# A change to a kernel

A Trainium2 kernel in raw Bass. Each change is traced through the code before it is run; then its result is given, and at the end why.

## The inputs

From the reference program:

~~~python
kernel_name = 'mk_audio_tower_d1_tok_audfeat256_r4_0cbbad'
~~~

The reference program's inputs, by name, type and shape:

~~~text
x: float32 [64, 1, 10240]
L0_tok_conv0_w: float32 [128, 1, 10]
L0_tok_conv0_b: float32 [128]
L0_tok_conv1_w: float32 [128, 128, 8]
L0_tok_conv1_b: float32 [128]
L0_tok_conv2_w: float32 [128, 128, 4]
L0_tok_conv2_b: float32 [128]
L0_tok_conv3_w: float32 [128, 128, 4]
L0_tok_conv3_b: float32 [128]
L0_tok_n0_w: float32 [128]
L0_tok_n0_b: float32 [128]
L0_tok_n1_w: float32 [128]
L0_tok_n1_b: float32 [128]
L0_tok_n2_w: float32 [128]
L0_tok_n2_b: float32 [128]
L0_tok_n3_w: float32 [128]
L0_tok_n3_b: float32 [128]
L0_tok_n4_w: float32 [128]
L0_tok_n4_b: float32 [128]
L0_tok_mlp_w1: float32 [128, 512]
L0_tok_mlp_b1: float32 [512]
L0_tok_mlp_w2: float32 [512, 512]
L0_tok_mlp_b2: float32 [512]
L0_tok_mlp_w3: float32 [512, 1]
L0_tok_mlp_b3: float32 [1]
L0_attn_wq: float32 [1024, 64]
L0_attn_wkv: float32 [128, 64]
L0_attn_wo: float32 [64, 1024]
L0_attn_q_norm_w: float32 [64]
L0_attn_k_norm_w: float32 [64]
L0_ffn_gamma: float32 [64]
L0_ffn_beta: float32 [64]
L0_ffn_Wr: float32 [64, 8]
L0_ffn_br: float32 [8]
L0_ffn_W1: float32 [8, 64, 128]
L0_ffn_b1: float32 [8, 128]
L0_ffn_W2: float32 [8, 128, 64]
L0_ffn_b2: float32 [8, 64]
~~~

## The kernel

This version passes the check below. Parts that the changes do not touch are left out, as marked.

~~~python
from contextlib import ExitStack, contextmanager
import numpy as np
import concourse.bass as bass
from concourse import mybir
F32 = mybir.dt.float32
BF16 = mybir.dt.bfloat16
F32R = mybir.dt.float32r
U32 = mybir.dt.uint32
ALU = mybir.AluOpType
ACT = mybir.ActivationFunctionType
AX_X = mybir.AxisListType.X
B = 64
L = 10240
C = 128
K0, ST0, PAD0 = 10, 5, 3
T0, T1, T2, T3 = 2048, 512, 256, 128
TN = T3 // 2
DMLP = 512
NH, DH = 16, 64
E, HID = 8, 128
# ... lines 21 to 23 left out
QUADS = B // 4
KR = K0 + 1
NG = 8
GR = NG * KR
GC = T0 // NG
# ... lines 29 to 33 left out
def offsets(table):
    at, out = 0, {}
# ... lines 36 to 39 left out
def pipeline(eng, count, stages, unroll=2):
# ... lines 41 to 61 left out
        before = names[:names.index(stage)]
        for m in range(n, -1, -1):
            for s in reversed(before):
                if bank[s] == bank[stage] and 0 <= m - lag[s] < count:
                    return s, i + (m - lag[s] - lo)
            before = names
        return None
    return prev
ORDER_CONV = [
# ... lines 71 to 85 stand in the diff
    return (lambda: eng.tensor_copy(high, x),
            lambda: eng.tensor_tensor(low, x, high.bitcast(F32), ALU.subtract))
def three_passes(pe, out, wh, wl, xh, xl, start, stop):
    pe.matmul(out, wh, xh, start=start, stop=False)
    pe.matmul(out, wh, xl, start=False, stop=False)
    return pe.matmul(out, wl, xh, start=False, stop=stop)
def audio_tower(nc, A, out):
    const_at, n_const = offsets(CONSTS)
    with ExitStack() as ctx:
        def sb(name, shape, dt=F32):
            return ctx.enter_context(nc.sbuf_tensor(name, shape, dt))
        def sem(name):
            return ctx.enter_context(nc.semaphore(name))
        ps = ctx.enter_context(nc.psum_tensor("ps", [128, 8, 512], F32))
        const = sb("const", [128, n_const])
        K = {name: const[:, a:a + n] for name, (a, n) in const_at.items()}
        par = sb("par", [128, len(PARAMS)])
        P_ = {name: par[:, n:n + 1] for n, name in enumerate(PARAMS)}
        mw1 = sb("mw1", [128, DMLP])
        mw2 = sb("mw2", [128, 4, DMLP])
        mcol = sb("mcol", [128, 13])
# ... lines 107 to 116 stand in the diff
        w0h, w0l = (sb(n, [GR, NG, C], F32R) for n in ("w0h", "w0l"))
        w123h, w123l = (sb(n, [128, 16, C], F32R) for n in ("w123h", "w123l"))
        onesr = sb("onesr", [128, 128], F32R)
        wmean = sb("wmean", [128, 16])
        w0mean = sb("w0mean", [GR, NG + 1])
        w0t = sb("w0t", [128, GR])
        gram = sb("gram", [GR, GR])
        bcen = sb("bcen", [128, 3])
        epsc = sb("epsc", [128, 2])
        carrier = sb("carrier", [128, 2])
# ... lines 127 to 133 left out
        w0 = raw.enter_context(nc.sbuf_tensor("w0", [GR, NG + 1, C], F32))
        w123 = raw.enter_context(nc.sbuf_tensor("w123", [128, 16, C], F32))
# ... lines 136 to 140 left out
        with nc.Block() as block:
            @block.sync
            def _(sp):
                sp.dma_start(const[:], A["const"]).then_inc(ld_const, 16)
                sp.dma_start(par[:], A["par"]).then_inc(ld_const, 16)
                sp.dma_start(w0[:], A["w0"]).then_inc(ld_const, 16)
# ... lines 147 to 153 left out
            def _(ve):
# ... lines 155 to 158 left out
                ve.tensor_reduce(w0mean[:], w0[:], AX_X, ALU.add).then_inc(su_v, 1)
                ve.wait_ge(su_v, 3)
                ve.tensor_scalar(w0mean[:], w0mean[:], 1.0 / C, None, ALU.mult).then_inc(su_v, 1)
                ve.wait_ge(su_v, 4)
                ve.tensor_tensor(w0[:], w0[:], w0mean[:].unsqueeze(2).to_broadcast([GR, NG + 1, C]),
                                 ALU.subtract).then_inc(su_v, 1)
                ve.tensor_copy(identb[:], K["ident"]).then_inc(su_v, 1)
                ve.tensor_copy(maskb[:], K["mask"].unsqueeze(1).to_broadcast([128, 4, 128])).then_inc(su_v, 1)
                ve.wait_ge(ld_conv, 16)
                ve.tensor_reduce(wmean[:], w123[:], AX_X, ALU.add).then_inc(su_v, 1)
                ve.wait_ge(su_v, 8)
                ve.tensor_scalar(wmean[:], wmean[:], 1.0 / C, None, ALU.mult).then_inc(su_v, 1)
                ve.wait_ge(su_v, 9)
                ve.tensor_tensor(w123[:], w123[:], wmean[:].unsqueeze(2).to_broadcast([128, 16, C]),
                                 ALU.subtract).then_inc(su_v, 1)
# ... lines 174 to 178 left out
                ve.tensor_tensor(gram[:], ps[0:GR, 2, 0:GR], K["gmask"][0:GR, 0:GR], ALU.mult).then_inc(su_v, 1)
                ve.wait_ge(ld_late, 13 * 16)
                ve.scalar_tensor_tensor(out=wqk[:], in0=qkw[:, 0:DH], scalar=float(DH) ** -0.5,
                                        in1=qkw[:, DH:2 * DH], op0=ALU.mult, op1=ALU.mult).then_inc(su_v, 1)
                high, low = split(ve, w0h[:], w0l[:], w0[:, 0:NG, :])
# ... lines 184 to 186 left out
                high, low = split(ve, w123h[:], w123l[:], w123[:])
# ... lines 188 to 190 left out
                ve.tensor_copy(onesr[:], K["ones"]).then_inc(su_v, 1)
                ve.wait_ge(su_v, 19)
            @block.tensor
            def _(pe):
                pe.wait_ge(ld_const, 48)
                pe.wait_ge(su_v, 5)
                pe.transpose(ps[:, 0, 0:GR], w0[:, NG, :], K["ident"][0:GR, 0:GR]).then_inc(su_p, 1)
                pe.matmul(ps[:, 1, 0:3], K["cmat"], par[:, 0:3], start=True, stop=True).then_inc(su_p, 1)
                pe.wait_ge(su_v, 11)
                pe.matmul(ps[0:GR, 2, 0:GR], w0t[:], w0t[:], start=True, stop=True).then_inc(su_p, 1)
        raw.close()
        V = dict(carrier=carrier, ps=ps, K=K, P=P_, w0h=w0h, w0l=w0l, w123h=w123h, w123l=w123l, onesr=onesr,
# ... lines 203 to 216 left out
                def _(po):
                    po.sem_clear(range(min(numbers), max(numbers) + 1))
        with ExitStack() as tok:
            V["h3"] = tok.enter_context(nc.sbuf_tensor("h3", [128, B * T3], F32))
# ... lines 221 to 223 left out
            V["h4"] = tok.enter_context(nc.sbuf_tensor("h4", [128, B, TN], F32))
# ... lines 225 to 228 left out
def conv_phase(nc, A, V, sem):
    ps, K, P_, epsc, bcen = V["ps"], V["K"], V["P"], V["epsc"], V["bcen"]
    w0h, w0l, w123h, w123l, onesr = (V[n] for n in ("w0h", "w0l", "w123h", "w123l", "onesr"))
    gram, h3 = V["gram"], V["h3"]
    prev = previous(ORDER_CONV, PAIRS)
    with ExitStack() as ctx:
        def sb(name, shape, dt=F32):
            return ctx.enter_context(nc.sbuf_tensor(name, shape, dt))
        x8 = sb("x8", [GR, 2, 2 * GC])
        xh, xl = (sb(n, [GR, 2, 2 * GC], F32R) for n in ("x0h", "x0l"))
# ... lines 239 to 253 left out
        filled = {s: sem("cf_" + s) for s, _, _ in ORDER_CONV}
# ... lines 255 to 258 left out
        s_xh = sem("s_xh")
        s_xl = sem("s_xl")
# ... lines 261 to 281 left out
        with nc.Block() as block:
            @block.sync
            def _(sp):
                def load(i, lo):
                    if lo >= 2:
                        sp.wait_ge(s_xs, i - 1)
                    sp.dma_start(x8[:, lo % 2, :], A["x8"][bass.ds(i * GR, GR), :]).then_inc(ld_x[lo % 2], 16)
                pipeline(sp, PAIRS, [(load, 0)])
            @block.tensor
            def _(pe):
# ... lines 292 to 307 left out
                    def f(i, lo):
                        bank_free(stage, i, lo)
                        pe.wait_ge(s_xl, i + 1)
                        for q in (2 * half, 2 * half + 1):
                            for g in range(2):
                                last = three_passes(pe, ps[:, q, g * GC:(g + 1) * GC], w0h[:, 2 * q + g, :],
                                                    w0l[:, 2 * q + g, :], xh[:, lo % 2, row * GC:(row + 1) * GC],
                                                    xl[:, lo % 2, row * GC:(row + 1) * GC], True, True)
                        last.then_inc(filled[stage], 1)
                    return f
                def conv1(row):
                    stage = "conv1" + "ab"[row]
                    def f(i, lo):
                        bank_free(stage, i, lo)
                        pe.wait_ge(s_pad0[row], i + 1)
                        for t in range(8):
                            a, q = t // 4, t % 4
                            at = q * PH0 + a
# ... lines 326 to 329 left out
                def conv23(stage, hh, hl, w_at, n_out, padded):
                    def f(i, lo):
                        bank_free(stage, i, lo)
                        pe.wait_ge(padded, i + 1)
                        for t in range(4):
                            at = (t % 2) * (n_out + 1) + t // 2
# ... lines 336 to 342 left out
                    def f(i, lo):
                        bank_free("var" + s, i, lo)
                        pe.wait_ge(s_sql[s], i + 1)
                        pe.matmul(bank["var" + s][:, 0:WIDTH[s]], onesr[:], sqh[s][:], start=True, stop=False)
                        pe.matmul(bank["var" + s][:, 0:WIDTH[s]], onesr[:], sql[s][:], start=False,
                                  stop=True).then_inc(filled["var" + s], 1)
# ... lines 349 to 360 left out
                    def f(i, lo):
                        ac.wait_ge(filled[stage], i + 1)
                        if row == 1:
                            ac.wait_ge(s_h0l[f"conv0a{half}"], i + 1)
                        elif lo >= 1:
                            ac.wait_ge(s_h0l[f"conv0b{half}"], i)
                        ac.activation(h0f[:, half, :, :], ps[:, 2 * half:2 * half + 2, :], ACT.Relu, bias=P_["e0"],
                                      scale=P_["g0"]).then_inc(s_h0[stage], 1)
                    return f
                def square(s, stage):
                    def f(i, lo):
                        ac.wait_ge(filled[stage], i + 1)
                        if lo >= 1:
                            ac.wait_ge(s_sql[s], i)
                        ac.activation(sq[s][:], YB[s], ACT.Square, bias=bcen[:, BIAS[s]:BIAS[s] + 1]
                                      ).then_inc(s_sq[s], 1)
                    return f
                def rsqrt(s):
                    def f(i, lo):
                        ac.wait_ge(filled["var" + s], i + 1)
                        if lo >= 1:
                            ac.wait_ge((s_act if s == "3" else s_hl)[s], i)
                        ac.activation(rs[s][:], bank["var" + s][:, 0:WIDTH[s]], ACT.Ln, bias=epsc[:, 0:1],
                                      scale=1.0 / (C - 1)).then_inc(s_ln[s], 1)
                        ac.wait_ge(s_ln[s], i + 1)
                        ac.activation(rs[s][:], rs[s][:], ACT.Exp, scale=-0.5).then_inc(s_rs[s], 1)
# ... lines 387 to 395 left out
                    def f(i, lo):
                        ac.wait_ge(s_yn[s], i + 1)
                        ac.activation(rs[s][:], rs[s][:], ACT.Relu, bias=P_["e" + s[0]], scale=P_["g" + s[0]]
                                      ).then_inc(s_act[s], 1)
# ... lines 400 to 415 left out
            def _(ve):
# ... lines 417 to 421 left out
                def scaled(i, lo):
# ... lines 423 to 426 left out
                    high, low = split(ve, xh[:, lo % 2, :], xl[:, lo % 2, :], xs[:])
# ... lines 428 to 434 left out
                def split0(row, half):
                    stage = "conv0" + "ab"[row] + "01"[half]
                    def f(i, lo):
# ... lines 438 to 442 left out
                        high, low = split(ve, oh, ol, h0f[:, half, :, :])
# ... lines 444 to 447 left out
                def split_sq(s):
                    def f(i, lo):
                        ve.wait_ge(s_sq[s], i + 1)
                        if lo >= 1:
                            ve.wait_ge(filled["var" + s], i)
                        high, low = split(ve, sqh[s][:], sql[s][:], sq[s][:])
                        high().then_inc(s_sqh[s], 1)
                        ve.wait_ge(s_sqh[s], i + 1)
                        low().then_inc(s_sql[s], 1)
                    return f
                def norm(s):
                    def f(i, lo):
                        ve.wait_ge(s_rs[s], i + 1)
                        ve.scalar_tensor_tensor(out=rs[s][:], in0=YB[s], scalar=bcen[:, BIAS[s]:BIAS[s] + 1],
                                                in1=rs[s][:], op0=ALU.add, op1=ALU.mult).then_inc(s_yn[s], 1)
# ... lines 463 to 494 left out
            def _(po):
# ... lines 496 to 500 left out
                def pad0(row):
                    def f(i, lo):
                        po.wait_ge(s_h0l["conv0" + "ab"[row] + "0"], i + 1)
                        po.wait_ge(s_h0l["conv0" + "ab"[row] + "1"], i + 1)
                        for h in (h0h[:, row, :], h0l[:, row, :]):
                            for to, frm in ((0, 1), (PH0, 3 * PH0), (3 * PH0 - 1, PH0 - 1),
                                            (4 * PH0 - 1, 4 * PH0 - 2)):
                                last = copy_edge(h[:, to:to + 1], h[:, frm:frm + 1])
                        last.then_inc(s_pad0[row], 1)
                    return f
                def pad1(i, lo):
                    po.wait_ge(s_hl["1a"], i + 1)
                    po.wait_ge(s_hl["1b"], i + 1)
# ... lines 514 to 517 left out
                def pad2(i, lo):
                    po.wait_ge(s_hl["2"], i + 1)
# ... lines 520 to 523 left out
                stages = {"pad0a": pad0(0), "pad0b": pad0(1), "pad1": pad1, "pad2": pad2}
                pipeline(po, PAIRS, [(stages[s], lag) for s, lag in (
                    ("pad0a", 0), ("pad0b", 0), ("pad2", 2), ("pad1", 1)
                )])
def importance_phase(nc, V, sem):
    ps, K, h3, cs = V["ps"], V["K"], V["h3"], V["cs"]
    mw1, mw2, mcol = V["mw1"], V["mw2"], V["mcol"]
    NT = 4 * T3
    prev = previous(ORDER_MLP, QUADS)
# ... lines 533 to 545 stand in the diff
        with nc.Block() as block:
            @block.tensor
            def _(pe):
                def layer1(m):
                    def f(i, lo):
# ... lines 551 to 558 stand in the diff
                        p = prev(f"m2{m}", i, lo)
# ... lines 560 to 577 stand in the diff
                pipeline(pe, QUADS, [(stages[s], lag) for s, lag, _ in ORDER_MLP])
                pe.wait_ge(s_imp, 1)
                pe.matmul(ps[:, 0, 0:B], K["ones"], imp[:], start=True, stop=True).then_inc(s_tot, 1)
                pe.wait_ge(s_imp, 3)
                pe.matmul(ps[:, 1, 0:B], K["stri"], impn[:], start=True, stop=True)
                pe.matmul(ps[:, 1, B:2 * B], K["tri"], impn[:], start=True, stop=True).then_inc(s_tot, 1)
            @block.scalar
            def _(ac):
# ... lines 586 to 601 stand in the diff
                ac.preload_act_table_set("gelu_and_others")
                pipeline(ac, QUADS, [s for m in range(4) for s in ((gelu1(m), 0), (gelu2(m), 1))])
                ac.wait_ge(filled["m3"], QUADS)
# ... lines 605 to 610 stand in the diff
                ve.reciprocal(rtot[:], ps[:, 0, 0:B]).then_inc(s_imp, 1)
                ve.wait_ge(s_imp, 2)
                ve.scalar_tensor_tensor(out=impn[:], in0=imp[:], scalar=float(TN), in1=rtot[:], op0=ALU.mult,
                                        op1=ALU.mult).then_inc(s_imp, 1)
                ve.wait_ge(s_tot, 2)
                ve.tensor_copy(cs[:], ps[:, 1, 0:2 * B].rearrange("p (k b) -> p k b", k=2)).then_inc(s_cum, 1)
                ve.wait_ge(s_cum, 1)
def pool_phase(nc, V, sem):
    ps, K, P_, epsc = V["ps"], V["K"], V["P"], V["epsc"]
    h3, cs, h4, mv, rstd = V["h3"], V["cs"], V["h4"], V["mv"], V["rstd"]
    prev = previous(ORDER_POOL, PAIRS)
    with ExitStack() as ctx:
        def sb(name, shape, dt=F32):
            return ctx.enter_context(nc.sbuf_tensor(name, shape, dt))
# ... lines 625 to 628 left out
        st = sb("pst", [128, 6])
# ... lines 630 to 632 left out
        xh = sb("xh", [128, 2, C])
# ... lines 634 to 636 left out
        filled = {s: sem("pf_" + s) for s, _, _ in ORDER_POOL}
# ... lines 638 to 640 left out
        s_xh, s_h4, s_st4, s_mv, s_all = (sem("p_" + n) for n in ("xh", "h4", "st4", "mv", "all"))
        read = {"hT": s_hT, "pool": s_xh, "poolT": s_h4}
        with nc.Block() as block:
            @block.tensor
            def _(pe):
# ... lines 646 to 664 left out
                def pool_t(i, lo):
# ... lines 666 to 668 left out
                    pe.wait_ge(s_xh, i + 1)
                    pe.transpose(ps[:, 1, 0:128], xh[:, lo % 2, :], K["ident"]).then_inc(filled["poolT"], 1)
# ... lines 671 to 755 left out
def attention_phase(nc, V, sem):
    ps, K, epsc = V["ps"], V["K"], V["epsc"]
    h4, mv, rstd = V["h4"], V["mv"], V["rstd"]
    wqkv, wo, wqk, identb, maskb = V["wqkv"], V["wo"], V["wqk"], V["identb"], V["maskb"]
    T, QK = C, NH * DH
    prev = previous(ORDER_ATT, B)
    HH = NH // 2
    with ExitStack() as ctx:
        def sb(name, shape, dt=F32):
            return ctx.enter_context(nc.sbuf_tensor(name, shape, dt))
# ... lines 766 to 789 left out
        st = sb("ast", [T, 6])
        mvs = sb("amvs", [T, 2])
        lrs = sb("alrs", [T, B])
        filled = {s: sem("af_" + s) for s, _, _ in ORDER_ATT}
# ... lines 794 to 796 left out
        S = {n: sem("a_" + n) for n in names + tuple(quarters)}
# ... lines 798 to 802 left out
        with nc.Block() as block:
            @block.tensor
            def _(pe):
# ... lines 806 to 815 left out
                    def f(i, lo):
                        bank_free(stage, i, lo)
                        if lo == 0:
                            pe.wait_ge(S["zero"], 3)
                        pe.wait_ge(S["xT"], i + 1)
                        pe.matmul(bank[stage][:, 0:n], xT[:, lo % 2, :], wh[:, at:at + n], start=True, stop=False)
                        pe.matmul(bank[stage][:, 0:n], xT[:, lo % 2, :], wl[:, at:at + n], start=False,
                                  stop=True).then_inc(filled[stage], 1)
                    return f
                def q_t(h):
                    def f(i, lo):
                        bank_free(f"qt{h}", i, lo)
                        pe.wait_ge(S[f"qr{h}"], i + 1)
                        for p in range(4):
                            at = (4 * h + p) * 2 * DH
                            last = pe.transpose(bank[f"qt{h}"][:, p * T:(p + 1) * T], qr[:, at:at + 2 * DH], K["ident"])
                        last.then_inc(filled[f"qt{h}"], 1)
# ... lines 833 to 853 left out
                    def f(i, lo):
                        bank_free(f"pt{q}", i, lo)
                        pe.wait_ge(S[f"pn{q}"], i + 1)
                        for n in range(4):
                            last = pe.transpose(bank[f"pt{q}"][:, n * T:(n + 1) * T], pb[:, lo % 2, 4 * q + n, :],
                                                K["ident"])
                        last.then_inc(filled[f"pt{q}"], 1)
# ... lines 861 to 886 left out
            def _(ve):
                def layer_norm(i, lo):
# ... lines 889 to 895 left out
                    high, low = split(ve, xn[:, lo % 2, 0:DH], xn[:, lo % 2, DH:2 * DH], xf[:])
# ... lines 897 to 905 left out
                    ve.tensor_copy(xT[:, lo % 2, :], bank["xt"][:, 0:T]).then_inc(S["xT"], 1)
# ... lines 907 to 964 left out
                    def f(i, lo):
                        ve.wait_ge(S[f"ex{q}"], i + 1)
                        if lo >= 2:
                            ve.wait_ge(S[f"pn{q}"], i - 1)
                        ve.reciprocal(rc[:, lo % 2, 4 * q:4 * q + 4], sm[:, lo % 2, 4 * q:4 * q + 4]
                                      ).then_inc(S[f"rc{q}"], 1)
                    return f
                def p_copy(q):
                    def f(i, lo):
                        ve.wait_ge(filled[f"pt{q}"], i + 1)
                        if lo >= 1:
                            ve.wait_ge(filled[f"pv{q // 2}"], i)
                        ve.tensor_copy(pT[:, 4 * q:4 * q + 4, :], bank[f"pt{q}"].rearrange("p (h t) -> p h t", h=4)
                                       ).then_inc(S[f"pT{q}"], 1)
# ... lines 979 to 994 left out
                high, low = split(ve, wh[:], wl[:], wqkv[:])
# ... lines 996 to 1013 left out
            def _(ac):
# ... lines 1015 to 1050 left out
                    def f(i, lo):
                        ac.wait_ge(filled[f"qt{h}"], i + 1)
                        if lo >= 2:
                            ac.wait_ge(filled[f"sc{2 * h}"], i - 1)
                            ac.wait_ge(filled[f"sc{2 * h + 1}"], i - 1)
                        ac.activation(qT[:, lo % 2, 4 * h:4 * h + 4, :],
                                      bank[f"qt{h}"].rearrange("p (h t) -> p h t", h=4), ACT.Copy
                                      ).then_inc(S[f"qT{h}"], 1)
                    return f
                def o_copy(h):
                    def f(i, lo):
                        ac.wait_ge(filled[f"pv{h}"], i + 1)
                        if lo >= 1:
                            ac.wait_ge(filled["wo"], i)
                        ac.activation(oT[:, 4 * h:4 * h + 4, :], bank[f"pv{h}"].rearrange("p (h t) -> p h t", h=4),
                                      ACT.Copy).then_inc(S[f"oT{h}"], 1)
# ... lines 1067 to 1073 left out
                ac.wait_ge(S["mv"], B)
                ac.activation(lrs[:], mv[:, :, 1], ACT.Ln, bias=epsc[:, 0:1]).then_inc(S["all"], 1)
# ... lines 1076 to 1079 left out
            def _(po):
                def rotate(part, at, n, products):
                    def f(i, lo):
                        po.wait_ge(S[products], i + 1)
                        if lo >= 1:
                            if part == "k":
                                po.wait_ge(S["kn"], i)
                            else:
                                po.wait_ge(filled[f"qt{part}"], i)
                            po.wait_ge(S["sqa" if part == "0" else "sqb"], i)
# ... lines 1090 to 1092 left out
                def normalize(q):
                    def f(i, lo):
                        po.wait_ge(S[f"rc{q}"], i + 1)
                        p = pb[:, lo % 2, 4 * q:4 * q + 4, :]
                        po.tensor_tensor(p, p, rc[:, lo % 2, 4 * q:4 * q + 4].unsqueeze(2).to_broadcast([T, 4, T]),
                                         ALU.mult).then_inc(S[f"pn{q}"], 1)
                    return f
                def v_pass(i, lo):
                    po.wait_ge(S["v"], i + 1)
                    if lo >= 2:
                        po.wait_ge(filled["pv0"], i - 1)
                        po.wait_ge(filled["pv1"], i - 1)
                    po.tensor_tensor(vs[:, lo % 2, :], vt[:, lo % 2, :], K["ones"][:, 0:DH], ALU.mult
# ... lines 1106 to 1109 left out
                pipeline(po, B, [(stages[s], lag) for s, lag in (
                    ("add1", 2), ("addk", 2), ("pn3", 4), ("pn2", 4), ("pn1", 3), ("add0", 1), ("vp", 3), ("pn0", 3)
                )])
def ffn_phase(nc, V, out, sem):
    ps, K, epsc = V["ps"], V["K"], V["epsc"]
    h4, mv, rstd = V["h4"], V["mv"], V["rstd"]
    fcol, fwr, fbr, fw1, fb1, fw2, fb2 = (V[n] for n in ("fcol", "fwr", "fbr", "fw1", "fb1", "fw2", "fb2"))
    T, NT = C, 4 * C
# ... lines 1118 to 1132 stand in the diff
        idf = sb("fidf", [T, 4, 2])
        df = sb("fdf", [T, 4])
        ex = sb("fex", [T, 4])
        ex1 = sb("fex1", [T, 4])
# ... lines 1137 to 1143 stand in the diff
        with nc.Block() as block:
            @block.tensor
            def _(pe):
                def x_t(i, lo):
                    p = prev("xt", i, lo)
                    if p:
# ... lines 1150 to 1156 stand in the diff
                    if p:
# ... lines 1158 to 1164 stand in the diff
            @block.scalar
            def _(ac):
                ac.preload_act_table_set("natural_log_exp_and_others")
                def rsqrt(i, lo):
                    ac.wait_ge(S["m3"], i + 1)
                    ac.activation(l3[:], m3[:, lo % 2, :, 1], ACT.Ln, bias=epsc[:, 0:1]).then_inc(S["l3"], 1)
                    ac.wait_ge(S["l3"], i + 1)
                    if lo >= 2:
                        ac.wait_ge(S["x2"], i - 1)
                    ac.activation(r3[:, lo % 2, :], l3[:], ACT.Exp, scale=-0.5).then_inc(S["r3"], 1)
                def affine(i, lo):
                    ac.wait_ge(filled["xt"], i + 1)
# ... lines 1177 to 1183 stand in the diff
                    if lo >= 1:
# ... lines 1185 to 1196 stand in the diff
                    if lo >= 2:
                        ve.wait_ge(S["x2"], i - 1)
                    for r in range(4):
                        last = ve.tensor_scalar(xs1[:, lo % 2, r, :],
                                                h4[:, bass.ds(4 * i + r, 1), :].rearrange("p a n -> p (a n)"),
                                                mv[:, bass.ds(4 * i + r, 1), 0:1].rearrange("p a n -> p (a n)"),
                                                rstd[:, bass.ds(4 * i + r, 1)], ALU.subtract, ALU.mult)
                    last.then_inc(S["x1"], 1)
                    ve.wait_ge(S["x1"], i + 1)
                    if lo >= 1:
                        ve.wait_ge(S["m3"], i)
                    for r in range(4):
                        last = ve.bn_stats(st[:, r, :], xs1[:, lo % 2, r, :])
                    last.then_inc(S["st"], 1)
                    ve.wait_ge(S["st"], i + 1)
                    if lo >= 2:
                        ve.wait_ge(S["r3"], i - 1)
                    stand_alone(ve, V)
                    for r in range(4):
                        last = ve.bn_aggr(m3[:, lo % 2, r, :], st[:, r, :])
                    last.then_inc(S["m3"], 1)
                def second_norm(i, lo):
                    ve.wait_ge(S["r3"], i + 1)
# ... lines 1220 to 1226 stand in the diff
                    ve.wait_ge(filled["lg"], i + 1)
                    if lo >= 1:
                        ve.wait_ge(S["idx"], 2 * i)
                    ve.tensor_tensor(lg[:], ps[:, 1, 0:4 * E].rearrange("p (r e) -> p r e", r=4),
                                     fbr[:].unsqueeze(1).to_broadcast([T, 4, E]), ALU.add).then_inc(S["lg"], 1)
                    ve.wait_ge(S["lg"], i + 1)
                    stand_alone(ve, V)
                    for r in range(4):
                        last = ve.max(top[:, r, :], lg[:, r, :])
                    last.then_inc(S["top"], 1)
                    ve.wait_ge(S["top"], i + 1)
                    if lo >= 1:
                        ve.wait_ge(S["ex"], i)
                    ve.tensor_tensor(df[:], top[:, :, 1], top[:, :, 0], ALU.subtract).then_inc(S["df"], 1)
                    for r in range(4):
                        last = ve.max_index(idx[:, r, :], top[:, r, :], lg[:, r, :])
                    last.then_inc(S["idx"], 1)
                    ve.wait_ge(S["idx"], 2 * i + 1)
                    ve.tensor_copy(idf[:], idx[:, :, 0:2]).then_inc(S["idx"], 1)
                def spread(i, lo):
                    ve.wait_ge(S["ex"], i + 1)
                    ve.wait_ge(S["idx"], 2 * i + 2)
                    if lo >= 1:
                        ve.wait_ge(S["wf"], 2 * i)
                    ve.tensor_scalar(ex1[:], ex[:], 1.0, None, ALU.add).then_inc(S["w"], 1)
# ... lines 1252 to 1254 left out
                    ve.tensor_tensor(w12[:, 1, :], w12[:, 0, :], ex[:], ALU.mult).then_inc(S["w"], 1)
                    ve.wait_ge(S["w"], 3 * i + 3)
                    for k in range(2):
                        last = ve.tensor_tensor(hot[:, k, :, :], K["iota8"].unsqueeze(1).to_broadcast([T, 4, E]),
                                                idf[:, :, k:k + 1].to_broadcast([T, 4, E]), ALU.is_equal)
                    last.then_inc(S["wf"], 1)
                    ve.wait_ge(S["wf"], 2 * i + 1)
                    ve.tensor_tensor(hot[:], hot[:], w12[:].unsqueeze(3).to_broadcast([T, 2, 4, E]), ALU.mult
                                     ).then_inc(S["done"], 1)
# ... lines 1264 to 1274 stand in the diff
        yo = sb("fyo", [T, 2, 2, DH])
        filled = {s: sem("ef_" + s) for s, _, _ in ORDER_EXP}
# ... lines 1277 to 1289 stand in the diff
                    def f(i, lo):
                        pe.wait_ge(s_h[e], i + 1)
                        if e == 0 and lo >= 2:
# ... lines 1293 to 1299 stand in the diff
                stages = {**{f"w1{e}": up(e) for e in range(E)}, **{f"w2{e}": down(e) for e in range(E)}}
                pipeline(pe, PAIRS, [(stages[s], lag) for s, lag, _ in ORDER_EXP])
            @block.scalar
            def _(ac):
# ... lines 1304 to 1314 stand in the diff
                pipeline(ac, PAIRS, [(gelu(e), 0) for e in range(E)])
            @block.vector
            def _(ve):
                def bias(i, lo):
                    ve.wait_ge(filled["w27"], i + 1)
                    if lo >= 2:
                        ve.wait_ge(X["yw"], i - 1)
                    ve.tensor_tensor(yb[:, lo % 2, :, :], ps[:, 2 + 2 * (lo % 2):4 + 2 * (lo % 2), :],
                                     fb2[:].unsqueeze(1).to_broadcast([T, 2, E * DH]), ALU.add).then_inc(X["yb"], 1)
# ... lines 1324 to 1336 left out
            def _(po):
                def weigh(i, lo):
                    po.wait_ge(X["yb"], i + 1)
                    if lo >= 2:
                        po.wait_ge(X["ys"], i - 1)
# ... lines 1342 to 1349 left out
            def _(sp):
                def store(i, lo):
                    sp.wait_ge(X["yo"], i + 1)
                    sp.dma_start(out_v[:, bass.ds(2 * i, 2), :], yo[:, lo % 2, :, :]).then_inc(stored[lo % 2], 16)
                pipeline(sp, PAIRS, [(store, 0)])
                for s in stored:
                    sp.wait_ge(s, 16 * (PAIRS // 2))
# ... lines 1357 to 1370 left out
    return np.concatenate([np.asarray(cols[n], np.float32) for n, _ in CONSTS], 1)
# ... lines 1372 to 1378 left out
def kernel(**inputs):
# ... lines 1380 to 1386 left out
    w0 = np.zeros((NG, KR, NG + 1, C), np.float32)
# ... lines 1388 to 1393 left out
    mcol = np.concatenate([a["tok_mlp_b1"].reshape(4, 128).T, a["tok_mlp_b2"].reshape(4, 128).T,
                           a["tok_mlp_w3"].reshape(4, 128).T,
                           np.broadcast_to(a["tok_mlp_b3"].reshape(1, 1), (128, 1))], 1)
    halves = np.concatenate([np.arange(0, DH, 2), np.arange(1, DH, 2)])
    wq = a["attn_wq"].reshape(NH, DH, DH)[:, halves].reshape(NH * DH, DH)
    wkv = a["attn_wkv"]
    arrays = {
        "x8": x8.reshape(PAIRS * GR, 2 * GC),
        "const": shape_constants(),
        "par": par,
        "w0": w0.reshape(GR, NG + 1, C),
        "w123": np.concatenate(taps, 1),
        "mw1": a["tok_mlp_w1"],
        "mw2": a["tok_mlp_w2"].reshape(4, 128, DMLP).transpose(1, 0, 2),
        "mcol": mcol,
# ... lines 1409 to 1418 stand in the diff
    }
    nc = _bacc.Bacc("TRN2", target_bir_lowering=False, num_devices=1)
    A = {}
    for name in list(arrays):
        v = np.ascontiguousarray(arrays.pop(name))
        arrays[f"in_{name}"] = v
        A[name] = nc.dram_tensor(f"in_{name}", v.shape, F32, kind="ExternalInput").ap()
    out = nc.dram_tensor("out", (B, C, TN), F32, kind="ExternalOutput").ap()
# ... lines 1427 to 1429 left out
~~~

## The check

Each version is built for the chip and then run in the instruction-level simulator with its race detector on. The run must end, and the outputs must be finite and agree with the reference within bounds. A version can fail by a data race, a semaphore race, a deadlock, NaN or inf, wrong values, a read of memory that it has not written, or a refusal by the build. The simulator fills memory that was never written with NaN and refuses most reads of bytes that still belong to an earlier tile.

## Change 1, to the kernel above

~~~diff
--- before.py
+++ after.py
@@ -71,15 +71,14 @@
     ("conv1a", 2, "ya"), ("statu", 0, "aux"), ("var3", 5, "var"), ("conv0a1", 1, "y0b"), ("statv", 0, "var"),
     ("conv1b", 2, "yb"), ("conv0b0", 1, "y0a"), ("var1a", 2, "var"), ("conv0b1", 1, "y0b"),
     ("var1b", 2, "var"), ("conv2", 3, "aux"), ("conv3", 4, "yb"), ("conv0a0", 0, "y0a"), ("var2", 3, "var")]
-ORDER_MLP = [("m10", 0, "z0"), ("m20", 1, "w0"), ("m11", 0, "z1"), ("m21", 1, "w1"), ("m12", 0, "z0"),
-             ("m22", 1, "w2"), ("m13", 0, "z1"), ("m23", 1, "w3"), ("m3", 2, "imp")]
+ORDER_MLP = [("m10", 1, "z0"), ("m20", 2, "w0"), ("m11", 1, "z1"), ("m21", 2, "w1"), ("m12", 1, "z0"),
+             ("m22", 2, "w2"), ("m13", 1, "z1"), ("m23", 2, "w3"), ("m3", 3, "imp")]
 ORDER_POOL = [("hT", 0, "h"), ("pool", 1, "p"), ("poolT", 2, "t")]
 ORDER_ATT = [("q0", 1, "m1"), ("pt3", 4, "p1"), ("pt2", 4, "p0"), ("kt", 2, "m1"), ("kv", 1, "m0"), ("qt0", 1, "m1"),
              ("pv0", 4, "m0"), ("sc0", 2, "s0"), ("xt", 0, "m1"), ("q1", 1, "m0"), ("sc1", 2, "s1"), ("sc2", 2, "s2"),
              ("sc3", 2, "s3"), ("pv1", 4, "m0"), ("qt1", 1, "m1"), ("pt0", 3, "p0"), ("pt1", 3, "p1"), ("wo", 4, "m0")]
 ORDER_ROUTE = [("xt", 1, "a"), ("lg", 2, "b")]
-ORDER_EXP = [("w10", 0, "h0"), ("w27", 1, "y")] + [
-    s for e in range(1, E) for s in ((f"w1{e}", 0, f"h{e % 2}"), (f"w2{e - 1}", 0, "y"))]
+ORDER_EXP = [s for e in range(E) for s in ((f"w1{e}", 0, f"h{e % 4}"), (f"w2{(e - 3) % E}", int(e < 3), "y"))]
 def stand_alone(ve, V):
     ve.tensor_copy(V["carrier"][:, 1:2], V["carrier"][:, 0:1])
 def split(eng, high, low, x):
@@ -107,10 +106,10 @@
         wqkv = sb("wqkv", [2 * DH, NH * DH + 2 * DH])
         wo = sb("wo", [128, NH // 2, DH])
         qkw = sb("qkw", [128, 2 * DH])
-        fcol = sb("fcol", [64, 2])
+        fcol = sb("fcol", [2 * DH, 2])
         fwr = sb("fwr", [DH, E])
         fbr = sb("fbr", [128, E])
-        fw1 = sb("fw1", [DH, E, HID])
+        fw1 = sb("fw1", [2 * DH, E, HID])
         fb1 = sb("fb1", [HID, E])
         fw2 = sb("fw2", [HID, E, DH])
         fb2 = sb("fb2", [128, E * DH])
@@ -533,13 +532,22 @@
     with ExitStack() as ctx:
         def sb(name, shape, dt=F32):
             return ctx.enter_context(nc.sbuf_tensor(name, shape, dt))
-        z1 = sb("z1", [128, 2, 4, NT])
+        w1h, w1l = (sb(n, [128, DMLP], F32R) for n in ("mw1h", "mw1l"))
+        w2h, w2l = (sb(n, [128, 4, DMLP], F32R) for n in ("mw2h", "mw2l"))
+        xh, xl = (sb(n, [128, 2, NT], F32R) for n in ("mxh", "mxl"))
+        z1f = sb("z1f", [128, 4, NT])
+        z1h, z1l = (sb(n, [128, 2, 4, NT], F32R) for n in ("z1h", "z1l"))
         z2 = sb("z2", [128, 2, 4, NT])
+        acc = sb("acc", [128, 4, NT])
         imp = sb("imp", [128, B])
         impn = sb("impn", [128, B])
         rtot = sb("rtot", [128, B])
         filled = {s: sem("mf_" + s) for s, _, _ in ORDER_MLP}
         s_z1 = [sem(f"s_z1{m}") for m in range(4)]
+        s_w, s_xh, s_xl = sem("s_w"), sem("m_xh"), sem("m_xl")
+        s_zh = [sem(f"s_zh{m}") for m in range(4)]
+        s_zl = [sem(f"s_zl{m}") for m in range(4)]
+        s_acc = [sem(f"s_acc{m}") for m in range(4)]
         s_z2 = [sem(f"s_z2{m}") for m in range(4)]
         s_sig, s_imp, s_tot, s_cum = sem("s_sig"), sem("s_imp"), sem("s_tot"), sem("s_cum")
         read = {**{f"m1{m}": s_z1[m] for m in range(4)}, **{f"m2{m}": s_z2[m] for m in range(4)}}
@@ -551,8 +559,10 @@
                         p = prev(f"m1{m}", i, lo)
                         if p:
                             pe.wait_ge(read[p[0]], p[1] + 1)
-                        pe.matmul(ps[:, m % 2, :], mw1[:, m * 128:(m + 1) * 128], h3[:, bass.ds(i * NT, NT)],
-                                  start=True, stop=True).then_inc(filled[f"m1{m}"], 1)
+                        pe.wait_ge(s_xl, i + 1)
+                        at = slice(m * 128, (m + 1) * 128)
+                        three_passes(pe, ps[:, m % 2, :], w1h[:, at], w1l[:, at], xh[:, lo % 2, :], xl[:, lo % 2, :],
+                                     True, True).then_inc(filled[f"m1{m}"], 1)
                     return f
                 def layer2(m):
                     def f(i, lo):
@@ -560,18 +570,18 @@
                         if p:
                             pe.wait_ge(read[p[0]], p[1] + 1)
                         if m == 0:
-                            pe.wait_ge(s_z1[3], i + 1)
+                            pe.wait_ge(s_zl[3], i + 1)
+                        at = slice(m * 128, (m + 1) * 128)
                         for k in range(4):
-                            last = pe.matmul(ps[:, 2 + m, :], mw2[:, k, m * 128:(m + 1) * 128], z1[:, lo % 2, k, :],
-                                             start=(k == 0), stop=(k == 3))
+                            last = three_passes(pe, ps[:, 2 + m, :], w2h[:, k, at], w2l[:, k, at],
+                                                z1h[:, lo % 2, k, :], z1l[:, lo % 2, k, :], k == 0, k == 3)
                         last.then_inc(filled[f"m2{m}"], 1)
                     return f
                 def layer3(i, lo):
-                    pe.wait_ge(s_z2[3], i + 1)
+                    pe.wait_ge(s_acc[3], i + 1)
                     for r in range(4):
-                        for k in range(4):
-                            last = pe.matmul(ps[:, 6, bass.ds(4 * i + r, 1)], z2[:, lo % 2, k, r * T3:(r + 1) * T3],
-                                             mcol[:, 8 + k:9 + k], start=(k == 0), stop=(k == 3))
+                        last = pe.matmul(ps[:, 6, bass.ds(4 * i + r, 1)], acc[:, 3, r * T3:(r + 1) * T3],
+                                         K["ones"][:, 0:1], start=True, stop=True)
                     last.then_inc(filled["m3"], 1)
                 stages = {**{f"m1{m}": layer1(m) for m in range(4)}, **{f"m2{m}": layer2(m) for m in range(4)},
                           "m3": layer3}
@@ -586,16 +596,16 @@
                 def gelu1(m):
                     def f(i, lo):
                         ac.wait_ge(filled[f"m1{m}"], i + 1)
-                        if lo >= 2:
-                            ac.wait_ge(filled["m23"], i - 1)
-                        ac.activation(z1[:, lo % 2, m, :], ps[:, m % 2, :], ACT.Gelu,
+                        if lo >= 1:
+                            ac.wait_ge(s_zl[m], i)
+                        ac.activation(z1f[:, m, :], ps[:, m % 2, :], ACT.Gelu,
                                       bias=mcol[:, m:m + 1]).then_inc(s_z1[m], 1)
                     return f
                 def gelu2(m):
                     def f(i, lo):
                         ac.wait_ge(filled[f"m2{m}"], i + 1)
                         if lo >= 2:
-                            ac.wait_ge(filled["m3"], i - 1)
+                            ac.wait_ge(s_acc[m], i - 1)
                         ac.activation(z2[:, lo % 2, m, :], ps[:, 2 + m, :], ACT.Gelu,
                                       bias=mcol[:, 4 + m:5 + m]).then_inc(s_z2[m], 1)
                     return f
@@ -605,6 +615,50 @@
                 ac.activation(imp[:], ps[:, 6, 0:B], ACT.Sigmoid, bias=mcol[:, 12:13]).then_inc(s_sig, 1)
             @block.vector
             def _(ve):
+                for n, (h, l, w) in enumerate(((w1h, w1l, mw1), (w2h, w2l, mw2))):
+                    high, low = split(ve, h[:], l[:], w[:])
+                    high().then_inc(s_w, 1)
+                    ve.wait_ge(s_w, 2 * n + 1)
+                    low().then_inc(s_w, 1)
+                ve.wait_ge(s_w, 4)
+                def split_x(i, lo):
+                    if lo >= 2:
+                        ve.wait_ge(filled["m13"], i - 1)
+                    x = h3[:, bass.ds(i * NT, NT)]
+                    high, low = split(ve, xh[:, lo % 2, :], xl[:, lo % 2, :], x)
+                    high().then_inc(s_xh, 1)
+                    ve.wait_ge(s_xh, i + 1)
+                    stand_alone(ve, V)
+                    low().then_inc(s_xl, 1)
+                def split_z(m):
+                    def f(i, lo):
+                        ve.wait_ge(s_z1[m], i + 1)
+                        if lo >= 2:
+                            ve.wait_ge(filled["m23"], i - 1)
+                        high, low = split(ve, z1h[:, lo % 2, m, :], z1l[:, lo % 2, m, :], z1f[:, m, :])
+                        high().then_inc(s_zh[m], 1)
+                        ve.wait_ge(s_zh[m], i + 1)
+                        low().then_inc(s_zl[m], 1)
+                    return f
+                def weigh(m):
+                    def f(i, lo):
+                        ve.wait_ge(s_z2[m], i + 1)
+                        w = mcol[:, 8 + m:9 + m]
+                        if m == 3:
+                            if lo >= 1:
+                                ve.wait_ge(filled["m3"], i)
+                        elif lo >= 1:
+                            ve.wait_ge(s_acc[m + 1], i)
+                        if m == 0:
+                            ve.tensor_scalar(acc[:, 0, :], z2[:, lo % 2, 0, :], w, None, ALU.mult
+                                             ).then_inc(s_acc[0], 1)
+                        else:
+                            ve.wait_ge(s_acc[m - 1], i + 1)
+                            ve.scalar_tensor_tensor(out=acc[:, m, :], in0=z2[:, lo % 2, m, :], scalar=w,
+                                                    in1=acc[:, m - 1, :], op0=ALU.mult, op1=ALU.add
+                                                    ).then_inc(s_acc[m], 1)
+                    return f
+                pipeline(ve, QUADS, [(split_x, 0)] + [s for m in range(4) for s in ((split_z(m), 1), (weigh(m), 2))])
                 ve.wait_ge(s_sig, 1)
                 ve.tensor_scalar(imp[:], imp[:], EPS, None, ALU.add).then_inc(s_imp, 1)
                 ve.wait_ge(s_tot, 1)
@@ -1118,15 +1172,17 @@
     with ExitStack() as ctx:
         def sb(name, shape, dt=F32):
             return ctx.enter_context(nc.sbuf_tensor(name, shape, dt))
-        xa = sb("xa", [DH, B * T])
+        xa = sb("xa", [2 * DH, B * T], F32R)
+        w1h, w1l = (sb(n, [2 * DH, E, HID], F32R) for n in ("fw1h", "fw1l"))
+        xr = sb("fxr", [2 * DH, NT], F32R)
         wf = sb("wf", [T, B, E])
         xs1 = sb("xs1", [T, 2, 4, DH])
         st = sb("fst", [T, 4, 6])
         m3 = sb("fm3", [T, 2, 4, 2])
         l3 = sb("fl3", [T, 4])
         r3 = sb("fr3", [T, 2, 4])
-        xs2 = sb("xs2", [T, 2, 4, 128])
-        xt = sb("fxt", [DH, 2, NT])
+        xs2 = sb("xs2", [T, 2, 4, 2, DH])
+        xt = sb("fxt", [2 * DH, 2, NT])
         lg = sb("flg", [T, 4, E])
         top = sb("ftop", [T, 4, 8])
         idx = sb("fidx", [T, 4, 8], U32)
@@ -1137,7 +1193,7 @@
         w12 = sb("fw12", [T, 2, 4])
         hot = sb("fhot", [T, 2, 4, E])
         filled = {s: sem("rf_" + s) for s, _, _ in ORDER_ROUTE}
-        names = ("x1", "st", "m3", "l3", "r3", "x2", "xt", "xa", "lg", "top", "idx", "df", "ex", "w", "wf", "done", "zero")
+        names = ("x1", "st", "m3", "l3", "r3", "x2", "xt", "xa", "lg", "top", "idx", "df", "ex", "w", "wf", "done", "zero", "xr")
         S = {n: sem("r_" + n) for n in names}
         prev = previous(ORDER_ROUTE, QUADS)
         read = {"xt": S["xt"], "lg": S["lg"]}
@@ -1150,7 +1206,7 @@
                         pe.wait_ge(read[p[0]], p[1] + 1)
                     pe.wait_ge(S["x2"], i + 1)
                     for r in range(4):
-                        last = pe.transpose(ps[:, 0, r * T:(r + 1) * T], xs2[:, lo % 2, r, :], K["ident"])
+                        last = pe.transpose(ps[:, 0, r * T:(r + 1) * T], xs2[:, lo % 2, r, :, :].rearrange("p a d -> p (a d)"), K["ident"])
                     last.then_inc(filled["xt"], 1)
                 def route(i, lo):
                     p = prev("lg", i, lo)
@@ -1158,7 +1214,7 @@
                         pe.wait_ge(read[p[0]], p[1] + 1)
                     pe.wait_ge(S["xt"], i + 1)
                     for r in range(4):
-                        last = pe.matmul(ps[:, 1, r * E:(r + 1) * E], xt[:, lo % 2, r * T:(r + 1) * T], fwr[:],
+                        last = pe.matmul(ps[:, 1, r * E:(r + 1) * E], xt[0:DH, lo % 2, r * T:(r + 1) * T], fwr[:],
                                          start=True, stop=True)
                     last.then_inc(filled["lg"], 1)
                 pipeline(pe, QUADS, [(x_t, 1), (route, 2)])
@@ -1177,7 +1233,7 @@
                     if lo >= 2:
                         ac.wait_ge(filled["lg"], i - 1)
                         ac.wait_ge(S["xa"], i - 1)
-                    ac.activation(xt[:, lo % 2, :], ps[0:DH, 0, :], ACT.Identity, bias=fcol[:, 1:2],
+                    ac.activation(xt[:, lo % 2, :], ps[:, 0, :], ACT.Identity, bias=fcol[:, 1:2],
                                   scale=fcol[:, 0:1]).then_inc(S["xt"], 1)
                 def expd(i, lo):
                     ac.wait_ge(S["df"], i + 1)
@@ -1185,12 +1241,6 @@
                         ac.wait_ge(S["w"], 3 * i)
                     ac.activation(ex[:], df[:], ACT.Exp).then_inc(S["ex"], 1)
                 pipeline(ac, QUADS, [(rsqrt, 0), (affine, 1), (expd, 2)])
-            @block.gpsimd
-            def _(po):
-                def keep(i, lo):
-                    po.wait_ge(S["xt"], i + 1)
-                    po.tensor_copy(xa[:, bass.ds(i * NT, NT)], xt[:, lo % 2, :]).then_inc(S["xa"], 1)
-                pipeline(po, QUADS, [(keep, 1)])
             @block.vector
             def _(ve):
                 def first_norm(i, lo):
@@ -1220,7 +1270,9 @@
                     if lo >= 2:
                         ve.wait_ge(filled["xt"], i - 1)
                     for r in range(4):
-                        last = ve.tensor_scalar(xs2[:, lo % 2, r, 0:DH], xs1[:, lo % 2, r, :], m3[:, lo % 2, r, 0:1],
+                        last = ve.tensor_scalar(xs2[:, lo % 2, r, :, :],
+                                                xs1[:, lo % 2, r, :].unsqueeze(1).to_broadcast([T, 2, DH]),
+                                                m3[:, lo % 2, r, 0:1],
                                                 r3[:, lo % 2, r:r + 1], ALU.subtract, ALU.mult)
                     last.then_inc(S["x2"], 1)
                 def best_two(i, lo):
@@ -1264,11 +1316,26 @@
                     ve.wait_ge(S["done"], i + 1)
                     ve.tensor_tensor(wf[:, bass.ds(4 * i, 4), :], hot[:, 0, :, :], hot[:, 1, :, :], ALU.add
                                      ).then_inc(S["wf"], 1)
-                ve.memset(xs2[:], 0.0).then_inc(S["zero"], 1)
+                def keep(i, lo):
+                    ve.wait_ge(S["xt"], i + 1)
+                    if lo >= 1:
+                        ve.wait_ge(S["xa"], i)
+                    ve.tensor_copy(xr[:], xt[:, lo % 2, :]).then_inc(S["xr"], 1)
+                    ve.wait_ge(S["xr"], i + 1)
+                    stand_alone(ve, V)
+                    at = bass.ds(i * NT, NT)
+                    ve.tensor_copy(xa[0:DH, at], xr[0:DH, :].bitcast(F32))
+                    ve.tensor_tensor(xa[DH:2 * DH, at], xt[DH:2 * DH, lo % 2, :], xr[DH:2 * DH, :].bitcast(F32),
+                                     ALU.subtract).then_inc(S["xa"], 1)
+                high, low = split(ve, w1h[:], w1l[:], fw1[:])
+                high().then_inc(S["zero"], 1)
                 ve.wait_ge(S["zero"], 1)
-                pipeline(ve, QUADS, [(first_norm, 0), (second_norm, 0), (best_two, 2), (spread, 2)])
+                low().then_inc(S["zero"], 1)
+                ve.wait_ge(S["zero"], 2)
+                pipeline(ve, QUADS, [(first_norm, 0), (second_norm, 0), (keep, 1), (best_two, 2), (spread, 2)])
+                ve.wait_ge(S["xa"], QUADS)
                 ve.wait_ge(S["wf"], 2 * QUADS)
-        hh = sb("fhh", [HID, 2, 2 * T])
+        hh = sb("fhh", [HID, 4, 2 * T])
         yb = sb("fyb", [T, 2, 2, E * DH])
         yw = sb("fyw", [T, 2, 2, E * DH])
         ys = sb("fys", [T, 2, DH])
@@ -1277,13 +1344,16 @@
         X = {n: sem("e_" + n) for n in ("yb", "yw", "ys", "yo")}
         s_h = [sem(f"e_h{e}") for e in range(E)]
         stored = [sem("stored0"), sem("stored1")]
+        HB = (0, 1, 6, 7)
         out_v = out.rearrange("b t d -> t b d")
         with nc.Block() as block:
             @block.tensor
             def _(pe):
                 def up(e):
                     def f(i, lo):
-                        pe.matmul(ps[:, e % 2, 0:2 * T], fw1[:, e, :], xa[:, bass.ds(i * 2 * T, 2 * T)], start=True,
+                        x = xa[:, bass.ds(i * 2 * T, 2 * T)]
+                        pe.matmul(ps[:, HB[e % 4], 0:2 * T], w1h[:, e, :], x, start=True, stop=False)
+                        pe.matmul(ps[:, HB[e % 4], 0:2 * T], w1l[:, e, :], x, start=False,
                                   stop=True).then_inc(filled[f"w1{e}"], 1)
                     return f
                 def down(e):
@@ -1293,7 +1363,7 @@
                             pe.wait_ge(X["yb"], i - 1)
                         for r in range(2):
                             last = pe.matmul(ps[:, 2 + 2 * (lo % 2) + r, e * DH:(e + 1) * DH],
-                                             hh[:, e % 2, r * T:(r + 1) * T], fw2[:, e, :], start=True, stop=True,
+                                             hh[:, e % 4, r * T:(r + 1) * T], fw2[:, e, :], start=True, stop=True,
                                              skip_group_check=True)
                         last.then_inc(filled[f"w2{e}"], 1)
                     return f
@@ -1304,11 +1374,11 @@
                 def gelu(e):
                     def f(i, lo):
                         ac.wait_ge(filled[f"w1{e}"], i + 1)
-                        if e >= 2:
-                            ac.wait_ge(filled[f"w2{e - 2}"], i + 1)
+                        if e >= 4:
+                            ac.wait_ge(filled[f"w2{e - 4}"], i + 1)
                         elif lo >= 1:
-                            ac.wait_ge(filled[f"w2{e + E - 2}"], i)
-                        ac.activation(hh[:, e % 2, :], ps[:, e % 2, 0:2 * T], ACT.Gelu,
+                            ac.wait_ge(filled[f"w2{e + E - 4}"], i)
+                        ac.activation(hh[:, e % 4, :], ps[:, HB[e % 4], 0:2 * T], ACT.Gelu,
                                       bias=fb1[:, e:e + 1]).then_inc(s_h[e], 1)
                     return f
                 ac.preload_act_table_set("gelu_and_others")
@@ -1409,10 +1479,10 @@
         "wqkv": np.concatenate([np.concatenate([wq.T, wkv[0:DH][halves].T, wkv[DH:].T], 1)] * 2, 0),
         "wo": a["attn_wo"].T.reshape(NH // 2, 2 * DH, DH).transpose(1, 0, 2),
         "qkw": np.broadcast_to(np.concatenate([a["attn_q_norm_w"][halves], a["attn_k_norm_w"][halves]]), (128, 2 * DH)),
-        "fcol": np.stack([a["ffn_gamma"], a["ffn_beta"]], 1),
+        "fcol": np.tile(np.stack([a["ffn_gamma"], a["ffn_beta"]], 1), (2, 1)),
         "fwr": a["ffn_Wr"],
         "fbr": np.broadcast_to(a["ffn_br"], (128, E)),
-        "fw1": a["ffn_W1"].transpose(1, 0, 2),
+        "fw1": np.tile(a["ffn_W1"].transpose(1, 0, 2), (2, 1, 1)),
         "fb1": a["ffn_b1"].T,
         "fw2": a["ffn_W2"].transpose(1, 0, 2),
         "fb2": np.broadcast_to(a["ffn_b2"].reshape(E * DH), (128, E * DH)),
~~~

### Trace

1. Hunks in order.
- Order tables: MLP lags become 1, 2, 3. ORDER_EXP uses four hidden banks, with w25, w26 and w27 lagging by one.
- Parameters: `fcol` and `fw1` grow from 64 to 128 partitions.
- MLP buffers: F32R halves of weights, x and z1; `z1f`, `acc`; semaphores `s_w`, `s_xh`, `s_xl`, `s_zh`, `s_zl`, `s_acc`.
- MLP PE: `three_passes` on banks 0-1 and 2-5; layer 3 is one matmul per column of bank 6.
- MLP ACT: new waits before z1f and z2 are overwritten.
- MLP VE: weight splits, `split_x`, `split_z`, `weigh`.
- Route: `xa` F32R with 128 partitions, `xr`, `xs2` duplicated, the zero memset dropped, `keep` moved from Pool to VE.
- Experts: `hh` with four slots, HB banks 0, 1, 6, 7, two matmuls per up.
- Host: `np.tile` for fcol and fw1.

2. MLP weights. Is `s_w` sound? For n=0: high gives 1, wait 1, low gives 2. For n=1: high gives 3, and the wait for 3 needs all three increments issued so far. Low gives 4 and VE waits for it. PE never waits on `s_w`, but m10 waits `s_xl >= 1`, and split_x(0) follows `ve.wait_ge(s_w, 4)`. mw1 and mw2 were loaded in the setup block, where VE waits on `ld_late`. Closed.

3. MLP x slots. split_x(2) rewrites slot 0 after `filled["m13"] >= 1`, meaning m13(0). The Trainium skill's TensorE page says matmuls complete in program order, so m10 to m12 of quad 0 are done too. split_x(15) needs m13(13), count 14 = i-1. `low` reads high after `s_xh >= i+1`. Closed.

4. MLP z1. gelu1(m)(i) rewrites the single `z1f[:, m]` after `s_zl[m] >= i`, so split_z(m)(i-1) has finished its low, the last reader. split_z(m)(i) rewrites slot i%2 of z1h after `filled["m23"] >= i-1`, so m23(i-2), the last reader, is done. m20(i) waits only for `s_zl[3] >= i+1`. Are m=0..2 covered? VE runs split_z(0), (1), (2) before split_z(3), and weigh(1) and weigh(2) are interleaved. The wait `s_zh[3]` comes later on the same in-order queue, and the ACT/VE queues are strict FIFO by the skill page. Earlier lows precede the last one there, the same shape as a loop that signals its last instruction. FIFO alone is not completion: the VectorE page denies visibility by DRAIN for a read, but adds that an intervening DVE op removes the stale read, and here PE's read is gated on the later low's completion. Closed.

5. MLP z2 and acc. gelu2(m)(i) reuses its slot after `s_acc[m] >= i-1`, so weigh(m)(i-2) is done. weigh(m)(i) rewrites acc[m] after `s_acc[m+1] >= i`, and for m=3 after `filled["m3"] >= i`. weigh(m) reads acc[m-1] after `s_acc[m-1] >= i+1`. Layer 3 waits `s_acc[3] >= i+1`. The value is the sum over m of z2[m] times its weight, then a sum over partitions by ones: the same as four accumulating matmuls. The ones are 1.0, since the variance matmul uses them with scale 1/(C-1). Closed.

6. Can MLP deadlock? Trip n of each engine:
- VE: split_x(n), split_z0(n-1), weigh0(n-2), …, weigh3(n-2).
- PE: m10(n-1), m20(n-2), …, m23(n-2), m3(n-3).
- ACT: gelu1_0(n), gelu2_0(n-1), ….

weigh3(n-2) needs m3(n-3), at the end of PE trip n. Before it, m13(n-1) needs gelu1_1(n-1), in ACT trip n-1 after gelu2_0(n-2), which needs m20(n-2), earlier in PE trip n. m20(n-2) needs zl[3](n-2), from VE trip n-1. gelu1_m(n-1) needs zl[m](n-2), also VE trip n-1. m3(n-3) needs acc[3](n-3), VE trip n-1. split_x(n) needs m13(n-2), from PE trip n-1. Every edge points to an earlier place. The last trips only drop stages. No cycle.

7. MLP PSUM. m12(i) shares bank 0 with m10(i); `prev` gives s_z1[0] >= i+1. m10(i) follows m12(i-1) through s_z1[2] >= i. In layer 2, `k == 0` starts and `k == 3` stops, and each group has its own bank. Bank 6 columns are now single start/stop matmuls, so clearing bits loses nothing. Closed.

8. SBUF in the MLP: per partition weights 20 KiB, x 8, z1f 8, z1h/l 32, z2 16, acc 8, with h3 32. The constants' width and some persistent buffers are left out, so the total cannot be formed; the printed parts leave ample room.

9. Route, xs2. The memset used to cover columns 64:128. Now `xs2[:, lo % 2, r, :, :]` is written over [128,2,64] from a step-0 broadcast, so all 128 columns exist before `S["x2"]`. The transpose gives 128 rows, the second half a copy. affine writes 128 partitions with the tiled fcol. route reads `xt[0:DH]` against fwr[64]. Closed.

10. Route, keep. xr is written, then waited with `S["xr"] >= i+1`. xa[0:64] takes the rounded part; xa[64:128] takes x minus the rounded part, both inputs starting at partition 64, the same quadrant. The copy into xa[0:64] has no increment, yet the following op on the queue signals, and its only reader is PE in the next block, after `S["xa"] >= QUADS`. The next keep waits `xa >= i` before rewriting xr. affine(i) waits `xa >= i-1` for slot i%2: right. `xr` is in the names.

11. Route deadlock? VE trip n reaches keep(n-1) after second_norm(n). affine(n-1) follows rsqrt(n), which needs first_norm(n), already passed; it also needs x_t(n-1), lg of n-3 and xa of n-3, all earlier. expd(n-2) waits on best_two(n-2), after keep(n-1), and affine(n-1) precedes expd in ACT. Does the removed Pool block leave a wait without a producer? `S["xa"]` is now raised by VE once per trip. No cycle.

12. Experts PE order: w10, w25', w11, w26', w12, w27', w13, w20, w14, w21, w15, w22, w16, w23, w17, w24 (prime = previous pair). `up` has no wait. Is its bank read? w14 (bank 0) follows w20, which waited `s_h[0] >= i+1`. w15 follows w21, w16 w22, w17 w23. w10(i+1) follows w24(i), w11 follows w25(i), w12 w26(i), w13 w27(i). All eight close. y banks 2-5 do not meet HB.

13. hh: gelu(4)(i) waits w20(i); gelu(0)(i) waits w24(i-1); gelu(3)(i) waits w27(i-1), which PE issues before w13(i). gelu(5) waits w21(i), issued after w14, which has no wait. No cycle. `bias` waits w27, still the last down of a pair, and w20(i) still guards the slot with `yb >= i-1`. The tail trip runs w25, w26, w27 of pair 31.

14. Expert values: w1h has fw1 in both halves, so w1h with xa gives wh(xh+xl), and w1l gives wl(xh+xl). All operands are F32R written by VE as F32R. The host arrays are [128,2] and [128,8,128], matching the tiles; their DMA lines are left out.

15. No fault was found. The riskiest access is the wait-free `up` into HB banks; `pe.wait_ge(s_h[e], i + 1)` in the `down` just before each reuse closes it. The forecast is a pass, with residual doubt over unseen space totals.

Verdict before the run: it passes the check (chance of passing: 87 in 100).

### Result

The version passed the check.

## Why change 1 passed

A near version failed with a data race:

~~~text
RaceCondition: Single-core race (core 0)
WRITE(carrier) without proper synchronization with prior op WRITE(carrier) which is DVE instruction #1178, but this WRITE is only synchronized with DVE instructions through #1177.
Prior Instruction I-3470 : DVE TensorCopy out=[dt.float32@carrier_set+1:[[2, 128], [1, 1]]] in=[dt.float32@carrier_set:[[2, 128], [1, 1]]] 
Current Instruction I-3474 : DVE TensorCopy out=[dt.float32@carrier_set+1:[[2, 128], [1, 1]]] in=[dt.float32@carrier_set:[[2, 128], [1, 1]]] 
~~~

From that version to this one:

~~~diff
--- before.py
+++ after.py
@@ -628,6 +628,6 @@
                     high, low = split(ve, xh[:, lo % 2, :], xl[:, lo % 2, :], x)
                     high().then_inc(s_xh, 1)
+                    ve.wait_ge(s_xh, i + 1)
                     stand_alone(ve, V)
-                    ve.wait_ge(s_xh, i + 1)
                     low().then_inc(s_xl, 1)
                 def split_z(m):
@@ -1323,6 +1323,6 @@
                     ve.tensor_copy(xr[:], xt[:, lo % 2, :]).then_inc(S["xr"], 1)
                     ve.wait_ge(S["xr"], i + 1)
+                    stand_alone(ve, V)
                     at = bass.ds(i * NT, NT)
-                    stand_alone(ve, V)
                     ve.tensor_copy(xa[0:DH, at], xr[0:DH, :].bitcast(F32))
                     ve.tensor_tensor(xa[DH:2 * DH, at], xt[DH:2 * DH, lo % 2, :], xr[DH:2 * DH, :].bitcast(F32),
~~~

The rule comes from the message: a DVE write must be synchronized with the previous DVE write of the same bytes. Queue order does not satisfy it. `stand_alone` always writes `V["carrier"][:, 1:2]`, so each call needs a wait that covers the one before.

In `split_x` the emitted order is high, `ve.wait_ge(s_xh, i + 1)`, `stand_alone(ve, V)`, low. When the second call's wait passes, the high of that quad is complete. It was issued after the previous carrier write, so that write is covered.

The near version called `stand_alone` before that wait. Where no other stage ran between two calls, the only wait between them then named the earlier high. This fits "only synchronized with DVE instructions through #1177": the high is #1177 and the carrier copy #1178. The ids fit as well: I-3470 is the carrier copy, then wait, low, high, and the next carrier copy is I-3474. That is likely `split_x` of quads 0 and 1, where `split_z` and `weigh` do not run yet and `lo >= 2` adds no wait; the message names only the tensor.

In `keep` the differing lines only move `at = bass.ds(i * NT, NT)` past the call. `ve.wait_ge(S["xr"], i + 1)` precedes `stand_alone` in both, and covers the preceding carrier write in the same way.

On a chip. No chip run of this version is shown, and a pass in the simulator leaves that open.

The trace in hindsight. The forecast was right. Steps 2 to 7 and 9 to 13 carried it by closing the data, slot, bank and deadlock questions. The trace never mentions `stand_alone` or `carrier`: step 3 covers only `xh` and `xl`, and step 10 only `xr` and `xa`, so the access that broke in the near version was left unchecked. Step 15 named the HB banks as riskiest instead. Step 8 could not form the space total and step 14 left the DMA lines open; the pass settles both for the simulator and the build.

To carry over. When a change adds calls to a helper that writes one fixed scratch location, check that between each two calls the engine has an explicit drain or a wait that covers the earlier call's write; a wait placed just after the helper does not cover it if the increment it names was issued before the helper.
